# A change to a kernel

A Trainium2 kernel in raw Bass. Each change is traced through the code before it is run; then its result is given, and at the end why.

## The inputs

From the reference program:

~~~python
kernel_name = 'mk_decoder_preln_d2_seqx_r4_e06c68'
~~~

The reference program's inputs, by name, type and shape:

~~~text
x: float32 [16, 128, 256]
ctx_1024: float32 [16, 128, 256]
L0_attn_w_q: float32 [256, 1024]
L0_attn_w_k: float32 [256, 1024]
L0_attn_w_v: float32 [256, 1024]
L0_attn_w_u: float32 [1024, 256]
L0_attn_b_u: float32 [256]
L0_xattn_in_proj_w: float32 [768, 256]
L0_xattn_in_proj_b: float32 [768]
L0_xattn_out_proj_w: float32 [256, 256]
L0_xattn_out_proj_b: float32 [256]
L0_ffn_gamma: float32 [256]
L0_ffn_beta: float32 [256]
L0_ffn_w_q: float32 [2048, 256]
L0_ffn_keys: float32 [8, 64, 2, 128]
L0_ffn_key_in: float32 [4096, 256]
L0_ffn_key_out: float32 [4096, 256]
L1_attn_Wq: float32 [256, 256]
L1_attn_bq: float32 [256]
L1_attn_Wk: float32 [256, 256]
L1_attn_bk: float32 [256]
L1_attn_Wv: float32 [256, 256]
L1_attn_bv: float32 [256]
L1_attn_Wo: float32 [256, 256]
L1_attn_bo: float32 [256]
L1_attn_g: float32 [16]
L1_attn_Wg1: float32 [128, 256]
L1_attn_bg1: float32 [128]
L1_attn_Wg2: float32 [16, 128]
L1_attn_bg2: float32 [16]
L1_xattn_W: float32 [256, 256]
L1_xattn_b: float32 [256]
L1_ffn_gate_w: float32 [16, 256]
L1_ffn_expert_bias: float32 [16]
L1_ffn_w_gate: float32 [16, 256, 256]
L1_ffn_w_up: float32 [16, 256, 256]
L1_ffn_w_down: float32 [16, 256, 256]
L1_ffn_shared_gate_w: float32 [256, 256]
L1_ffn_shared_up_w: float32 [256, 256]
L1_ffn_shared_down_w: float32 [256, 256]
~~~

## The kernel

This version passes the check below. Parts that the changes do not touch are left out, as marked.

~~~python
import math
from contextlib import ExitStack
import concourse.bass as bass
from concourse import mybir
P = 128
D = 256
KD = D // P
NB = 16
PAIRS = NB // 2
NH = 16
UNITS = 8
LN_EPS = 1e-5
# ... lines 13 to 22 left out
    def __init__(self, sem, per):
        self.sem, self.per = sem, per
# ... lines 25 to 27 left out
    def __init__(self, sem, per=None, ahead=0):
        self.sem, self.per, self.ahead, self.i, self.k = sem, per, ahead, 0, 0
# ... lines 30 to 37 left out
class Scope:
    def __init__(self, nc, ctx, tag):
        self.nc, self.ctx, self.tag, self.sems, self.counted = nc, ctx, tag, [], []
    def sb(self, name, shape, dt=F32):
        return self.ctx.enter_context(self.nc.sbuf_tensor(f"{self.tag}_{name}", shape, dt))
    def ps(self, name, shape, dt=F32):
        return self.ctx.enter_context(self.nc.psum_tensor(f"{self.tag}_{name}", shape, dt))
    def sem(self, name):
        sem = self.ctx.enter_context(self.nc.semaphore(f"{self.tag}_{name}"))
        self.sems.append(sem)
        return sem
# ... lines 49 to 52 left out
        for sem in self.sems:
# ... lines 54 to 61 left out
    def __init__(self, s, x, name="ln", xn=None):
        self.x = x
        self.links = Chain(s.sem(f"{name}_links"), 2)
        self.stats = s.sb(f"{name}_stats", [P, 2, 6])
        self.mv = s.sb(f"{name}_mv", [P, 2, 2])
        self.var_eps = s.sb(f"{name}_var_eps", [P, 2])
        self.rstd = s.sb(f"{name}_rstd", [P, 2])
        self.power = s.sb(f"{name}_power", [P, 2])
        self.xn = s.sb(f"{name}_xn", [P, 2, D]) if xn is None else xn
        self.spare = s.sb(f"{name}_spare", [1, 1])
        self.var_ready = s.sem(f"{name}_var_ready")
        self.rstd_ready = s.sem(f"{name}_rstd_ready")
        self.xn_ready = s.sem(f"{name}_xn_ready")
        self.power_set = s.sem(f"{name}_power_set")
# ... lines 76 to 106 left out
    def transposed(self, pe, bank, ident, n, one=None):
# ... lines 108 to 114 left out
    def __init__(self, s, ident, mask, attnT, vector_copies):
        self.ident, self.mask, self.attnT, self.vector_copies = ident, mask, attnT, vector_copies
        self.links = Chain(s.sem("att_links"), UNITS, ahead=1)
        self.chunk_units = 2
        self.chunks = UNITS // self.chunk_units
        self.score_bank = [s.ps(f"score{n}", [P, 2, 512]) for n in range(2)]
        self.probT_bank = s.ps("probT_bank", [P, 512])
        self.out_bank = s.ps("out_bank", [P, 512])
        self.neg_max = s.sb("neg_max", [P, UNITS, 4])
        self.row_sum = s.sb("row_sum", [P, UNITS, 4])
        self.norm = s.sb("norm", [P, UNITS, 4])
        self.prob = s.sb("prob", [P, 4, 4, P])
        self.probT = s.sb("probT", [P, 2, 4 * P])
        self.scored = s.counting("scored", UNITS)
        self.max_ready = s.counting("max_ready", UNITS)
        self.exp_ready = s.counting("exp_ready", UNITS)
        self.normed = s.counting("normed", UNITS)
        self.transposed = s.counting("transposed", UNITS)
        self.probT_ready = s.counting("probT_ready", UNITS)
        self.weighted = s.counting("weighted", UNITS)
        self.out_ready = s.counting("out_ready", self.chunks + 1)
        self.part_links = Chain(s.sem("part_links"), self.chunks)
        self.parts_ready = s.counting("parts_ready", self.chunks)
        self.one = s.sb("one", [P, 1])
        self.one_set = s.sem("one_set")
        self.projected = s.sem("projected")
        self.bias_added = s.counting("bias_added", 1)
    def head_scores(self, n):
        return self.score_bank[n][:, :, 0:2 * P].rearrange("p a (t k) -> p a t k", t=2)
    def pe_scores(self, pe, i, u, par, qT, kT, first=False):
# ... lines 145 to 162 left out
    def act_exp(self, act, i, u, first=False):
# ... lines 164 to 201 left out
        self.pe_scores(pe, 0, 0, 0, qT, kT, first=True)
        self.pe_scores(pe, 0, 1, 0, qT, kT, first=True)
# ... lines 204 to 245 left out
        self.act_exp(act, 0, 0, first=True)
        self.act_exp(act, 0, 1, first=True)
# ... lines 248 to 281 left out
def stage_causal_attention(nc, x, ident, ident_bf, mask_bf, x_in, w_q, w_k, w_v, w_u, b_u, load_next):
    HD = 64
    HW = NH * HD
    MT = HW // P
    QK_SCALE = 1.0 / HD
# ... lines 287 to 290 left out
        w_nat = s.sb("w_nat", [P, 3, KD, HW])
        w = [s.sb(f"w_{part}", [P, 3, KD, HW], F32R) for part in ("high", "low")]
        wu_nat = w_nat[:, 0, :, :].rearrange("p k (t d) -> p (k t) d", d=D)
        wu = [s.sb(f"wu_{part}", [P, MT, D], F32R) for part in ("high", "low")]
        bu = s.sb("bu", [P, D])
        xnT = [s.sb(f"xnT_{part}", [P, KD, 2 * P], F32R) for part in ("high", "low")]
# ... lines 297 to 299 left out
        attnT = w_nat[:, 1, :, :].rearrange("p k (t q) -> p k t q", q=P)
        attn_parts = [s.sb(f"attnT_{part}", [P, 2, MT, P], F32R) for part in ("high", "low")]
        ln = LayerNorm(s, x)
        ring = Ring(s, SLOTS)
# ... lines 304 to 307 left out
        w_loaded = [s.sem(f"w_loaded{m}") for m in range(3)]
# ... lines 309 to 312 left out
        xn_high = s.counting("xn_high", 1)
# ... lines 314 to 493 left out
def split_product(pe, dst, left, right, first, last):
    for n, (a, b) in enumerate(((0, 0), (0, 1), (1, 0))):
        ins = pe.matmul(dst, left[a], right[b], start=first and n == 0, stop=last and n == 2)
    return ins
# ... lines 498 to 502 left out
class Ring:
    def __init__(self, s, slots):
        self.bank = [s.ps(f"ring{n}", [P, 512]) for n in range(2)]
        self.produced = [s.counting(f"produced{n}", (slots + 1 - n) // 2) for n in range(2)]
        self.emptied = [s.counting(f"emptied{n}", (slots + 1 - n) // 2) for n in range(2)]
# ... lines 508 to 512 left out
    def arrived(self, eng, n, r):
        eng.wait_ge(self.produced[r % 2].sem, self.produced[r % 2].at(n, r // 2 + 1))
        return self.bank[r % 2]
    def done(self, r):
        return self.emptied[r % 2].sem
# ... lines 518 to 521 left out
        for par in range(2):
            yield 2 * h + par, par
    for par in range(2):
# ... lines 525 to 529 left out
def exists(n):
    return not isinstance(n, int) or 0 <= n < PAIRS
# ... lines 532 to 534 left out
class Turner:
    def __init__(self, s, banks, ident, name="w"):
        self.banks, self.ident, self.jobs = banks, ident, []
        self.turned = [s.sem(f"{name}_turned{n}") for n in range(2)]
        self.copied = [s.sem(f"{name}_copied{n}") for n in range(2)]
        self.high_copied = s.sem(f"{name}_high_copied")
    def weight(self, w, wT, tiles):
        for k in range(KD):
            for t in range(0, tiles, 4):
                m = min(4, tiles - t)
                self.jobs.append(([w[:, t + j, k * P:(k + 1) * P] for j in range(m)], wT[:, k, t * P:(t + m) * P]))
    def turn(self, pe, n):
        blocks, _ = self.jobs[n]
        pe.wait_ge(self.copied[n % 2], n // 2)
        at = 0
        for b in blocks:
            rows = b.shape[0]
            last = pe.transpose(self.banks[n % 2][:, at:at + rows], b, self.ident[0:rows, 0:rows])
            at += rows
        last.then_inc(self.turned[n % 2], 1)
# ... lines 555 to 557 left out
    def _copy(self, eng, copy, parities):
        for n, (blocks, dst) in enumerate(self.jobs):
            parity = n % 2
            if parity in parities:
                eng.wait_ge(self.turned[parity], n // 2 + 1)
                cols = sum(b.shape[0] for b in blocks)
                copy(dst, self.banks[parity][:, 0:cols]).then_inc(self.copied[parity], 1)
    def all_on_act(self, act):
        self._copy(act, act.copy, (0, 1))
    def on_act(self, act):
        self._copy(act, act.copy, (0,))
    def on_dve(self, dve):
        self._copy(dve, dve.tensor_copy, (1,))
    def split_on_act(self, act):
        for n, (_, (high, _)) in enumerate(self.jobs):
            act.wait_ge(self.turned[n % 2], n // 2 + 1)
            act.copy(high, self.banks[n % 2][:, :]).then_inc(self.high_copied, 1)
    def split_on_dve(self, dve):
# ... lines 576 to 581 stand in the diff
def values_by_parity(dve, dst, src, bias, head_dim):
    for a in range(2):
        for b in range(2):
# ... lines 585 to 590 stand in the diff
        last = pe.matmul(dst, rows(k), w(k), start=(k == 0), stop=(k == KD - 1))
    return last
class TurnRing:
    def __init__(self, s, order, turns_before):
        self.order, self.turns_before = order, turns_before
        self.slot = {name: (bank, lead) for name, bank, lead in order}
        self.bank = [s.ps(f"ring{n}", [P, 512]) for n in range(2)]
        self.produced = [s.counting(f"produced{n}", 0) for n in range(2)]
        self.emptied = [s.counting(f"emptied{n}", 0) for n in range(2)]
    def _earlier(self, turn, name):
        bank, count = self.slot[name][0], 0
# ... lines 602 to 614 left out
        bank = self.slot[name][0]
# ... lines 616 to 619 left out
    def arrived(self, eng, i, name):
        bank = self.slot[name][0]
        eng.wait_ge(self.produced[bank].sem, self._count(i, 0, name) + 1)
        return self.bank[bank]
    def wait_filled(self, eng, i, name, ahead=0):
        eng.wait_ge(self.produced[self.slot[name][0]].sem, self._count(i, ahead, name) + 1)
    def done(self, name):
        return self.emptied[self.slot[name][0]].sem
    def wait_emptied(self, eng, i, name, ahead=0):
        bank = self.slot[name][0]
        eng.wait_ge(self.emptied[bank].sem, self._count(i, ahead, name) + 1)
class Shared:
    def __init__(self, s, name, words):
        self.WORDS = words
        self.words = s.sb(name, [P, words])
    def take(self, at, shape):
        n = math.prod(shape)
        assert at + n <= self.WORDS
        names = "abcd"[:len(shape)]
        sizes = {name: size for name, size in zip(names, shape)}
        return self.words[:, at:at + n].rearrange(f"p ({' '.join(names)}) -> p {' '.join(names)}", **sizes), at + n
class ChunkedInputs:
    N_LOADS = 7
    def __init__(self, shared, signals, ctx_in, w_in, b_in, w_out, b_out):
        self.ctx_in, self.w_in, self.b_in, self.w_out, self.b_out = ctx_in, w_in, b_in, w_out, b_out
        self.w_nat, at = shared.take(0, (8, D))
        self.ctx, at = shared.take(at, (2, D))
        self.bqk, at = shared.take(at, (2, KD))
        self.bv, at = shared.take(at, (P,))
        self.bo, at = shared.take(at, (D,))
        self.loaded = signals.sem("chunked_loaded")
        self.ctx_loaded = signals.sem("chunked_ctx_loaded")
    def load(self, sp):
        half = P // 2
        sp.dma_start(self.w_nat[:, 0:6, :], self.w_in.rearrange("(t p) n -> p t n", p=P)).then_inc(self.loaded, 16)
        sp.dma_start(self.w_nat[:, 6:8, :], self.w_out.rearrange("(t p) n -> p t n", p=P)).then_inc(self.loaded, 16)
# ... lines 656 to 664 left out
def stage_chunked_attention(nc, x, ident, head_mask, given, next_given):
    HD = D // NH
    CHUNK = P // 2
    NQ, NK, NV, NO = 0, D, 2 * D, 3 * D
    COUPLES = NH // 2
    QK_SCALE = 1.0 / 4.0
    with ExitStack() as ctx:
        s = Scope(nc, ctx, "x0")
        w_nat, bqk, bv, bo, ctx_sb = given.w_nat, given.bqk, given.bv, given.bo, given.ctx
        w_couples = s.sb("w_couples", [P, 2, D])
        wT = s.sb("wT", [P, KD, 8 * P])
# ... lines 676 to 679 left out
        xnT = s.sb("xnT", [P, KD, 2 * P])
# ... lines 681 to 688 left out
        attnT = s.sb("attnT", [P, 2, KD, P])
# ... lines 690 to 693 left out
        ring = TurnRing(s, (("keys", 0, 1), ("queries", 1, 1), ("xn", 1, 2), ("values", 0, 1), ("ctx", 1, 2)), 2)
        turner = Turner(s, ring.bank, ident)
# ... lines 696 to 709 left out
        turned = s.counting("turned", 4)
        copied = s.counting("copied", 4)
# ... lines 712 to 868 left out
        def _(act):
            def empty(i, name):
# ... lines 871 to 874 left out
                if name in ("xn", "ctx"):
                    dst = xnT if name == "xn" else ctxT
# ... lines 877 to 917 left out
        def _(dve):
            def shift(i, b):
# ... lines 920 to 925 left out
                dve.tensor_tensor(prob[:, :, :], by_head, top[:, :].unsqueeze(2).broadcast_to([P, NH, CHUNK]),
                                  ALU.subtract).then_inc(shifted.sem, 1)
# ... lines 928 to 939 left out
            def empty_values(i):
# ... lines 941 to 943 left out
                for a in range(2):
                    rows = slice(CHUNK * a, CHUNK * (a + 1))
# ... lines 946 to 950 left out
                last.then_inc(ring.done("values"), 1)
# ... lines 952 to 965 left out
            for i, _ in pairs_by_two(dve):
# ... lines 967 to 973 left out
                empty_values(i)
# ... lines 975 to 990 stand in the diff
        parity = s.sb("parity", [P, 2])
# ... lines 992 to 997 left out
        attnT = s.sb("attnT", [P, 2, KD, P])
# ... lines 999 to 1005 left out
        out = [s.ps(f"out{n}", [P, 512]) for n in range(2)]
# ... lines 1007 to 1012 stand in the diff
        static_exp = s.sem("static_exp")
# ... lines 1014 to 1033 left out
        def _(pool):
# ... lines 1035 to 1049 left out
            for i, par in pairs_by_two(pool):
                ln.root(pool, i + 3)
                add_bias(i)
                if exists(i + 2):
                    for b in range(2):
                        given.invert(pool, i + 2, ss[par], inv[par], b)
        @block.tensor
        def _(pe):
            pe.wait_ge(counts_begun, 1)
            def produce(i, name, par):
# ... lines 1060 to 1062 left out
                bank = ring.free(pe, i, name)
                if name == "xn":
# ... lines 1065 to 1076 stand in the diff
                        last = pe.matmul(bank[:, 2 * t:2 * t + 2],
                                         wg2_wide[:, 8 * t:8 * t + 8, :].rearrange("p h d -> p (h d)"), hsum[:, :],
# ... lines 1079 to 1087 stand in the diff
                    for b in range(2):
                        for t in range(KD):
                            last = pe.transpose(bank[:, (KD * b + t) * P:(KD * b + t + 1) * P],
                                                qk[par][:, b, at + t * P:at + (t + 1) * P], ident[:, :])
                last.then_inc(ring.filled(name), 1)
            def scores(n, b, first=False):
                for half in range(2):
                    u = 2 * b + half
                    if not first:
                        pe.wait_ge(exp_ready.sem, exp_ready.at(n, u - 1))
                    for t in range(KD):
                        for m in range(2):
                            rows = slice(64 * half + 32 * m, 64 * half + 32 * m + 32)
                            last = pe.matmul(score[half][:, m, t * 2 * P:(t + 1) * 2 * P], kT[rows, b, t, :],
                                             qM[rows, b, t, :, :].rearrange("p a q -> p (a q)"), start=True, stop=True,
# ... lines 1103 to 1113 left out
                                                 start=(a == 0), stop=(a == 1), skip_group_check=True)
                last.then_inc(weighted.sem, 1)
# ... lines 1116 to 1122 stand in the diff
            produce(-1, "hidden", 0)
            ring.wait_emptied(pe, -1, "xn")
# ... lines 1125 to 1130 left out
            scores(0, 0, first=True)
            for i, par in pairs_by_two(pe):
                produce(i, "xn", par)
# ... lines 1134 to 1137 left out
                if exists(i + 2):
                    ring.wait_emptied(pe, i, "xn")
# ... lines 1140 to 1153 left out
        def _(act):
            act.wait_ge(counts_begun, 1)
            def empty(i, name, n, par):
                if not exists(n):
# ... lines 1158 to 1164 stand in the diff
                                              bias=bg1[:, :], accum_out=hsum[:, b:b + 1])
                elif name == "logits":
# ... lines 1167 to 1173 left out
                last.then_inc(ring.done(name), 1)
            def exponentials(n, b, first=False):
# ... lines 1176 to 1182 left out
            def square(i, n, par, b):
                if not exists(n):
                    return
                ring.wait_emptied(act, i, f"qk{b}")
                given.square(act, n, qk[par], b)
            act.wait_ge(given.loaded, given.N_LOADS * 16)
# ... lines 1189 to 1208 left out
        def _(dve):
            dve.wait_ge(counts_begun, 1)
            def empty(i, name, n, par):
                if not exists(n):
                    return
                bank = ring.arrived(dve, i, name)
                if name in ("qk0", "qk1"):
                    last = dve.tensor_tensor(qk[par][:, int(name[2]), :], bank[:, :], bqk, ALU.add)
                elif name == "values":
                    last = values_by_parity(dve, v[par], bank, bv, HD)
# ... lines 1219 to 1224 stand in the diff
            def scale_heads(n, par, b):
                if not exists(n):
                    return
                dve.wait_ge(given.inverse_ready, 2 * n + b + 1)
                heads = qk[par][:, b, :].rearrange("p (h d) -> p h d", d=HD)
                dve.tensor_tensor(heads, heads, given.heads_of(inv[par], b).unsqueeze(2).broadcast_to([P, 2 * NH, HD]),
# ... lines 1231 to 1243 left out
            def normalise(i, b, par):
                dve.wait_ge(sum_inverted.sem, sum_inverted.at(i, b + 1))
                dve.wait_ge(gate_ready, i + 1)
                for t in range(KD):
                    last = dve.scalar_tensor_tensor(attnT[:, b, t, :], out[b][:, t * P:(t + 1) * P],
                                                    gate[par][:, t, b:b + 1], inv_sum[:, b, t, :], ALU.mult, ALU.mult)
                last.then_inc(normed.sem, 1)
            def add_residual(i, b):
                dve.wait_ge(projected.sem, projected.at(i, b + 1))
# ... lines 1253 to 1258 stand in the diff
                                                    AX.X, ALU.add))
            dve.tensor_scalar(parity[:, :], parity[:, :], 1.0 / 4.0, None, ALU.mult)
# ... lines 1261 to 1274 left out
            empty(-1, "values", 0, 0)
# ... lines 1276 to 1281 stand in the diff
                scale_heads(i + 1, 1 - par, 1)
# ... lines 1283 to 1293 left out
class LateInputs:
    NE = 16
    HID = 256
    BLOCK = 32
    LOADED = 16 * 3 * KD * (P // BLOCK)
    def __init__(self, s, ctx_in, w_in, b_in, gate_w, gate_b, s_gate, s_up, s_down, w_gate, w_up, w_down):
        self.ctx_in, self.w_in, self.b_in, self.gate_w, self.gate_b = ctx_in, w_in, b_in, gate_w, gate_b
        self.shared = (s_gate, s_up, s_down)
        self.first = [w[0:1, :, :] for w in (w_gate, w_up, w_down)]
        self.first_blocks = s.sb("first_blocks", [P, 3, KD, self.HID])
        self.blocks_loaded = s.sem("late_blocks_loaded")
        self.w_nat = s.sb("aligned_w", [P, 2, D])
        self.bias = s.sb("aligned_b", [P, KD])
        self.ctx_next = s.sb("ctx_next", [P, 2, D])
        self.ctx_all = s.sb("ctx_all", [P, NB, D])
        self.gw = s.sb("gw", [self.NE, D])
        self.gb_row = s.sb("gb_row", [1, self.NE])
        self.gate_bias = s.sb("gate_bias", [P, self.NE])
        self.experts_w = s.sb("experts_w", [P, 6, D])
        self.xnT = [s.sb(f"xnT_{part}", [P, KD, NB * P], F32R) for part in ("high", "low")]
        self.wT = [s.sb(f"wT0_{part}", [P, 3, KD, self.HID], F32R) for part in ("high", "low")]
        self.loaded = s.sem("late_loaded")
        self.ctx_loaded = s.sem("late_ctx_loaded")
        self.values_loaded = s.sem("late_values_loaded")
        self.gate_loaded = s.sem("late_gate_loaded")
        self.shared_loaded = s.sem("late_shared_loaded")
    def take_bank(self, s):
        self.route_bank = s.ps("route", [P, NB, 2, self.NE])
    def load_blocks(self, sp, dst, weights, loaded):
        n = self.BLOCK
        for m, w in enumerate(weights):
            blocks = w.rearrange("e (a i) (k b j) -> (e i) b k a j", i=n, k=KD, j=n)
# ... lines 1326 to 1329 left out
    def load(self, sp):
        pairs = self.ctx_in.rearrange("b t d -> t b d")
        sp.dma_start(self.w_nat[:, :, :], self.w_in.rearrange("(t p) n -> p t n", p=P)).then_inc(self.loaded, 16)
# ... lines 1333 to 1342 left out
def stage_aligned_attention(nc, x, ident, ones_row, late):
    SLOTS = 3
    NE = late.NE
    with ExitStack() as ctx:
        s = Scope(nc, ctx, "x1")
        w_nat, bias, ctx_next, ctx_all = late.w_nat, late.bias, late.ctx_next, late.ctx_all
# ... lines 1349 to 1351 left out
        xnT = s.sb("xnT", [P, KD, 2 * P])
# ... lines 1353 to 1360 left out
        ring = Ring(s, SLOTS)
# ... lines 1362 to 1374 left out
        turned = s.counting("turned", 1)
# ... lines 1376 to 1578 left out
        def _(dve):
# ... lines 1580 to 1591 left out
            def remainder_next(n):
# ... lines 1593 to 1595 left out
                high, low = (part[:, :, n * 2 * P:(n + 1) * 2 * P] for part in late.xnT)
# ... lines 1597 to 1634 left out
            for m, bank in enumerate(shared_banks):
                dve.wait_ge(shared_high, m + 1)
                high, low = (w[:, m, :, :].rearrange("p k n -> p (k n)") for w in late.wT)
                dve.tensor_tensor(low, bank[:, :], high, ALU.subtract).then_inc(shared_low, 1)
            remainder_next(PAIRS - 1)
class GatedInputs:
# ... lines 1641 to 1663 stand in the diff
        self.w_loaded = s.sem("gated_w_loaded")
        self.loaded = s.sem("gated_loaded")
        self.power_set = s.sem("gated_power_set")
        self.squared = s.sem("gated_squared")
        self.squares_ready = s.sem("gated_squares_ready")
        self.inverse_ready = s.sem("gated_inverse_ready")
# ... lines 1670 to 1678 stand in the diff
        for dst, b in zip((self.bg2, self.g_row), self.by_head):
            by_row = b.rearrange("(t j) -> j t", t=KD)
            for j in range(8):
                sp.dma_start(dst[HD * j:HD * (j + 1), :], by_row[j:j + 1, :].broadcast_to([HD, KD]),
                             allow_slow_non_contiguous=True).then_inc(loaded, 16)
        sp.dma_start(self.bg1[:, :], self.b_g1.rearrange("(p a) -> p a", a=1)).then_inc(loaded, 16)
    @staticmethod
    def heads_of(sums, b):
        return sums[:, 2 * NH * b:2 * NH * (b + 1)]
    def invert(self, pool, n, ss, inv, b):
        pool.wait_ge(self.squares_ready, 2 * n + b + 1)
        pool.tensor_tensor(self.heads_of(inv, b), self.heads_of(ss, b), self.heads_of(self.inv_power, b), ALU.pow) \
            .then_inc(self.inverse_ready, 1)
    def square(self, act, n, qk, b):
        if not (isinstance(n, int) and n == 0):
            act.wait_ge(self.squares_ready, 2 * n - 1 + b)
        act.activation(self.sq[:, b, :], qk[:, b, :], ACT.Square).then_inc(self.squared, 1)
# ... lines 1696 to 1703 left out
class KeyInputs:
    H, NK, R, SPLIT, PIECES = 8, 64, 32, 28, 8
    LOADED = 16 * (3 + PIECES + 2 * PIECES)
    LOW_WORDS = KD * (SPLIT * P + 2 * H * NK)
# ... lines 1708 to 1712 left out
    def __init__(self, nc, ctx, signals, low_parts, gamma, beta, w_q, keys, key_in, key_out):
        self.gamma, self.beta, self.w_q, self.keys, self.key_in, self.key_out = gamma, beta, w_q, keys, key_in, key_out
        s = Scope(nc, ctx, "f")
        self.gel = s.sb("gel", [P, self.R, 2 * P])
        kiT_low, fused_low = low_parts
        self.kiT = [s.sb("kiT_high", [P, KD, self.SPLIT, P], F32R), kiT_low]
        self.kiT_rest = s.sb("kiT_rest", [P, KD, self.R - self.SPLIT, P])
        self.fused = [s.sb("fused_high", [P, KD, 2 * self.H * self.NK], F32R), fused_low]
        self.bn_scale, self.bn_shift = s.sb("bn_scale", [P, KD]), s.sb("bn_shift", [P, KD])
        self.end_of_preparation = ctx.enter_context(ExitStack())
        p = Scope(nc, self.end_of_preparation, "fp")
        self.wq_nat = p.sb("wq_nat", [P, 2 * self.H, D])
        self.keys_nat = p.sb("keys_nat", [self.NK, self.H, 2, P])
        self.gamma_col, self.beta_col = p.sb("gamma_col", [P, KD]), p.sb("beta_col", [P, KD])
        self.loaded = signals.sem("keys_loaded")
    def load_first(self, sp):
        sp.dma_start(self.keys_nat[:, :, :, :], self.keys.rearrange("h n a w -> n h a w")).then_inc(self.loaded, 16)
        for dst, src in ((self.gamma_col, self.gamma), (self.beta_col, self.beta)):
            sp.dma_start(dst[:, :], src.rearrange("(k p) -> p k", p=P), allow_slow_non_contiguous=True).then_inc(self.loaded, 16)
    def load_piece(self, sp, c):
        jobs, rows = 2 * self.H // self.PIECES, self.R // self.PIECES
        sp.dma_start(self.wq_nat[:, jobs * c:jobs * (c + 1), :],
                     self.w_q.rearrange("(j p) d -> p j d", p=P)[:, jobs * c:jobs * (c + 1), :]).then_inc(self.loaded, 16)
        by_half = self.key_in.rearrange("(i r b) d -> b i r d", r=self.R, b=2)
        for b in range(2):
            sp.dma_start(self.gel[b * self.NK:(b + 1) * self.NK, rows * c:rows * (c + 1), :],
                         by_half[b][:, rows * c:rows * (c + 1), :]).then_inc(self.loaded, 16)
def stage_product_keys(nc, x, ident, given, shared, gated):
    H, NK, TOP = 8, 64, 8
    KW = P
    R = NK // 2
    SPLIT = 28
    PICKS = H * TOP
    TOKENS = NB * P
    HALF = P // 2
# ... lines 1748 to 1750 left out
    with ExitStack() as ctx:
# ... lines 1752 to 1757 left out
        h_pair, taken = shared.take(0, (KD, 2 * P))
        h_loaded = s.sem("h_loaded")
        with ExitStack() as prep_ctx:
# ... lines 1761 to 1767 left out
            xn = [p.sb(f"xn{n}", [P, 2, D]) for n in range(2)]
# ... lines 1769 to 1900 left out
            def _(dve):
# ... lines 1902 to 1937 left out
                dve.wait_ge(given.loaded, given.LOADED)
# ... lines 1939 to 1945 left out
        xb, taken = shared.take(taken, (KD, 2 * P))
# ... lines 1947 to 1949 left out
        sums, taken = shared.take(taken, (H, TOP, TOP))
        codes, taken = shared.take(taken, (3, 2, PICKS))
        xb_pair = [s.sb(f"xb_pair_{part}", [P, KD, 2 * P], F32R) for part in ("high", "low")]
        hT_pair = [s.sb(f"hT_pair_{part}", [P, KD, 2 * P], F32R) for part in ("high", "low")]
        spare = s.sb("spare", [1, 1])
        ints = s.sb("ints", [P, P], mybir.dt.int32)
        best, taken = shared.take(taken, (2, H, TOP))
        best_key = s.sb("best_key", [P, 2, H, TOP], U32)
        pick, taken = shared.take(taken, (H, TOP))
# ... lines 1959 to 1961 left out
        high = s.sb("high", [P, 2, PICKS], U32)
        weight, taken = shared.take(taken, (H, TOP))
# ... lines 1964 to 1969 left out
        sim_bank = [s.ps(f"sim{n}", [P, 512]) for n in range(2)]
# ... lines 1971 to 1998 left out
        TURN_AT, SIMS_AT, SECOND_AT = 0, 2, (23, 24, 26, 28)
# ... lines 2000 to 2010 stand in the diff
        gated_qk_emptied = s.sem("gated_qk_emptied")
        block = s.block()
        @block.sync
        def _(sp):
            for b in range(2):
                sp.dma_start(ko[b * NK:(b + 1) * NK, :, :],
                             given.key_out.rearrange("(i r b) d -> b i r d", r=R, b=2)[b]).then_inc(kept, 16)
# ... lines 2018 to 2021 left out
            gated.load(sp)
            sp.wait_ge(h_loaded, 16 * PAIRS)
        @block.gpsimd
        def _(pool):
            def xb_remainder(i):
                if exists(i):
                    pool.wait_ge(xb_high, i + 1)
                    pool.tensor_tensor(xb_pair[1][:, :, :], xb[:, :, :], xb_pair[0][:, :, :], ALU.subtract).then_inc(xb_low, 1)
            def pair_remainder(i):
                if exists(i):
# ... lines 2032 to 2034 left out
                    pool.tensor_tensor(hT_pair[1][:, :, :], h_pair[:, :, :], hT_pair[0][:, :, :],
                                       ALU.subtract).then_inc(h_low, 1)
# ... lines 2037 to 2046 left out
            pool.memset(gated.inv_power, -0.5).then_inc(gated.power_set, 1)
            pool.wait_ge(gated.power_set, 1)
# ... lines 2049 to 2054 left out
        def batch_norm(act, n):
# ... lines 2056 to 2063 left out
            act.copy(xb_pair[0][:, :, :], xb[:, :, :]).then_inc(xb_high, 1)
        def round_pair(act, n):
            if exists(n):
                act.copy(hT_pair[0][:, :, :], h_pair[:, :, :]).then_inc(h_high, 1)
# ... lines 2068 to 2070 left out
        def _(pe):
# ... lines 2072 to 2097 left out
            for i in pairs_but_last(pe):
                def activations(u):
                    q = u % 2
                    pe.wait_ge(act_used[q].sem, act_used[q].at(i, u // 2))
                    for j in range(2):
                        for k in range(KD):
                            dst, r = act_bank[q][:, j * 2 * P:(j + 1) * 2 * P], rows_of(u) + j
# ... lines 2105 to 2115 left out
                def weight_group(t, m):
# ... lines 2117 to 2124 left out
                    for j in range(GT):
                        for part in range(2):
                            for q in range(2):
                                rows = slice(q * HALF, (q + 1) * HALF)
# ... lines 2129 to 2143 left out
                def second_weights(r):
# ... lines 2145 to 2148 left out
                    if not exists(i + 1) and r in JOBS_AT:
                        if r == JOBS_AT[0]:
                            pe.wait_ge(gated.w_loaded, 16 * gated.N_WEIGHTS)
                            pe.wait_ge(sims_used.sem, sims_used.at(NB, 0))
                        turner.turn(pe, JOBS_AT.index(r))
                def gated_queries_and_keys(r):
                    if exists(i + 1):
                        return
                    if r == XN_AT:
                        turner.wait_all(pe)
                        gated.ln.transposed(pe, sim_bank[1], ident, 0).then_inc(gated_xn_turned, 1)
# ... lines 2160 to 2167 stand in the diff
                    if u == TURN_AT:
                        turn_codes(i, 0)
# ... lines 2170 to 2180 left out
        def _(act):
            def exponentials(i, t):
# ... lines 2183 to 2186 left out
                act.activation(weight[:, :, :], weight[:, :, :], ACT.Exp).then_inc(weight_exp, 1)
# ... lines 2188 to 2190 left out
            for i in pairs_but_last(act):
# ... lines 2192 to 2198 left out
                        act.wait_ge(sims_ready, 2 * i + 2)
                        batch_norm(act, i + 1)
# ... lines 2201 to 2209 stand in the diff
        @block.vector
        def _(dve):
            def choose(chain, i, t):
# ... lines 2213 to 2217 left out
                for ax in range(2):
                    for h in range(H):
                        last = dve.max(best[:, ax, h, :], sim_bank[ax][:, h * NK:(h + 1) * NK])
# ... lines 2221 to 2234 left out
                dve.tensor_tensor(weight[:, :, :], pick[:, :, :], pick[:, :, 0:1].broadcast_to([P, H, TOP]),
                                  ALU.subtract).then_inc(weight_in, 1)
# ... lines 2237 to 2297 left out
            def one_hot(chain, i, t):
# ... lines 2299 to 2303 left out
                turned = turn_bank[:, 0:3 * P].rearrange("p (m a t) -> p m a t", m=3, a=2)
# ... lines 2305 to 2343 left out
            def empty_queries_and_keys(b):
                dve.wait_ge(gated_qk_made, b + 1)
                dve.tensor_tensor(gated.qk[:, b, :], sim_bank[b][:, :], gated.bqk, ALU.add).then_inc(gated_qk_emptied, 1)
# ... lines 2347 to 2351 left out
            for i in pairs_but_last(dve):
                links.begin(i)
                if not exists(i + 1):
                    gated.ln.statistics(dve, 0)
                one_hot(links, i, 0)
                choose(links, i, 1)
                apply_weights(i, 0, lambda m: weigh(links, i, 1) if m == 0 else None)
# ... lines 2359 to 2368 stand in the diff
                    gated.sum_squares(dve, 0, gated.ss, 0)
                    empty_queries_and_keys(1)
                    gated.ln.statistics(dve, 2)
                    gated.sum_squares(dve, 0, gated.ss, 1)
# ... lines 2373 to 2375 left out
                if exists(i + 1):
                    links.end()
def stage_experts(nc, x, ident, late, w_gate, w_up, w_down, out, stored):
    NE = 16
    TOP = 8
    ROUTE_SCALE = 2.826
    HID = 256
# ... lines 2383 to 2387 left out
    with ExitStack() as ctx:
        s = Scope(nc, ctx, "m")
        gate_bias, xnT, route_bank = late.gate_bias, late.xnT, late.route_bank
# ... lines 2391 to 2398 left out
        wT = [late.wT, [s.sb(f"wT1_{part}", [P, 3, KD, HID], F32R) for part in ("high", "low")]]
        silu = s.sb("silu", [P, 2, GROUP])
        act_up = s.sb("act_up", [P, 2, GROUP])
        hidden = [s.sb(f"hidden_{part}", [P, 2, 2, GROUP], F32R) for part in ("high", "low")]
# ... lines 2403 to 2408 left out
        w_loaded = [s.sem("w_loaded"), late.blocks_loaded]
# ... lines 2410 to 2425 left out
        def _(sp):
            for done in (w_turned, w_high, w_low):
                sp.sem_inc(done.sem, 3)
# ... lines 2429 to 2454 left out
        def expert_on_pe(pe, e, par, last_one=False):
# ... lines 2456 to 2518 left out
        def _(dve):
            def copy_weights(e, par, m):
                wait(dve, w_high, e, m + 1)
                high, low = (w[:, m, :, :] for w in wT[par])
# ... lines 2523 to 2556 left out
            def expert_on_dve(e, par, last_one=False):
                def add(g):
                    for n in range(2):
                        wait(dve, y_ready[n], e, g + 1)
                        for t in range(2):
                            tile = 4 * g + 2 * n + t
                            weight = combine[:, tile, bass.ds(e, 1)] if not isinstance(e, int) else combine[:, tile, e:e + 1]
# ... lines 2564 to 2566 left out
                def remainder(g, m):
                    wait(dve, high_ready[m], e, g + 1)
                    dve.tensor_tensor(hidden[1][:, g % 2, m, :], act_up[:, m, :], hidden[0][:, g % 2, m, :],
                                      ALU.subtract).then_inc(low_ready[m].sem, 1)
# ... lines 2571 to 2616 left out
def decoder(nc, out, a):
    with ExitStack() as ctx:
# ... lines 2619 to 2626 left out
        shared = Shared(s, "shared", 3072)
        chunked = ChunkedInputs(shared, s, a["ctx_1024"], a["L0_xattn_in_proj_w"], a["L0_xattn_in_proj_b"],
                                a["L0_xattn_out_proj_w"], a["L0_xattn_out_proj_b"])
        stage_constants(nc, ident, ident_bf, causal_bf, head_mask, ones_row)
# ... lines 2631 to 2638 stand in the diff
            product_keys = KeyInputs(nc, keys_ctx, s, low_parts, a["L0_ffn_gamma"], a["L0_ffn_beta"], a["L0_ffn_w_q"], a["L0_ffn_keys"],
                                     a["L0_ffn_key_in"], a["L0_ffn_key_out"])
            stage_chunked_attention(nc, x, ident, head_mask, chunked, product_keys)
            stage_product_keys(nc, x, ident, product_keys, shared, gated)
# ... lines 2643 to 2645 left out
        stage_gated_attention(nc, x, ident, head_mask, gated, late.load)
# ... lines 2647 to 2671 left out
~~~

## The check

Each version is built for the chip and then run in the instruction-level simulator with its race detector on. The run must end, and the outputs must be finite and agree with the reference within bounds. A version can fail by a data race, a semaphore race, a deadlock, NaN or inf, wrong values, a read of memory that it has not written, or a refusal by the build. The simulator fills memory that was never written with NaN and refuses most reads of bytes that still belong to an earlier tile.

## Change 1, to the kernel above

~~~diff
--- before.py
+++ after.py
@@ -576,6 +576,19 @@
         for n, (_, (high, low)) in enumerate(self.jobs):
             dve.wait_ge(self.high_copied, n + 1)
             dve.tensor_tensor(low, self.banks[n % 2][:, :], high, ALU.subtract).then_inc(self.copied[n % 2], 1)
+    def first_split_on_act(self, act, n_split):
+        for n, (blocks, dst) in enumerate(self.jobs):
+            act.wait_ge(self.turned[n % 2], n // 2 + 1)
+            cols = sum(b.shape[0] for b in blocks)
+            if n < n_split:
+                act.copy(dst[0], self.banks[n % 2][:, 0:cols]).then_inc(self.high_copied, 1)
+            else:
+                act.copy(dst, self.banks[n % 2][:, 0:cols]).then_inc(self.copied[n % 2], 1)
+    def first_split_on_dve(self, dve, n_split):
+        for n, (blocks, (high, low)) in enumerate(self.jobs[:n_split]):
+            cols = sum(b.shape[0] for b in blocks)
+            dve.wait_ge(self.high_copied, n + 1)
+            dve.tensor_tensor(low, self.banks[n % 2][:, 0:cols], high, ALU.subtract).then_inc(self.copied[n % 2], 1)
     def wait_all(self, pe):
         for parity in range(2):
             pe.wait_ge(self.copied[parity], len(self.jobs[parity::2]))
@@ -585,6 +598,11 @@
             out, value, bias_heads = (ap.rearrange("p (h a d) -> p h a d", a=2, d=head_dim)[:, :, a, :]
                                       for ap in (dst[:, b, a, :], src[:, b * D:(b + 1) * D], bias[:, :]))
             last = dve.tensor_tensor(out, value, bias_heads, ALU.add)
+    return last
+def split_token_major(pe, dst, parts, rows, w, columns):
+    for k in range(KD):
+        last = split_product(pe, dst, [part[:, k, rows] for part in parts], [part[:, k, columns] for part in w],
+                             k == 0, k == KD - 1)
     return last
 def token_major(pe, dst, rows, w):
     for k in range(KD):
@@ -975,16 +993,16 @@
                 add_residual(i, 1)
 def stage_gated_attention(nc, x, ident, head_mask, given, load_next):
     HD, GH = given.HD, given.GH
-    NQ, NV, NO, NG = 0, 2 * D, 3 * D, 4 * D
+    QK, VALUES, HIDDEN = slice(0, 2 * D), slice(2 * D, 3 * D), slice(3 * D, 3 * D + GH)
     BATCHES = 4
     with ExitStack() as ctx:
         s = Scope(nc, ctx, "a1")
-        wT, wg2T = given.wT, given.wg2T
+        w_in, w_out, wg2T = given.w_in, given.w_out, given.wg2T
         wg2_wide = s.sb("wg2_wide", [P, NH, HD])
         bqk, bv, bo = given.bqk, given.bv, given.bo
         bg1, bg2, g_row = given.bg1, given.bg2, given.g_row
         bg2_neg = s.sb("bg2_neg", [P, KD])
-        xnT = [given.xnT, s.sb("xnT1", [P, KD, 2 * P])]
+        xnT = [given.xnT, [s.sb(f"xnT1_{part}", [P, KD, 2 * P], F32R) for part in ("high", "low")]]
         qk = [given.qk, s.sb("qk1", [P, 2, 2 * D])]
         ss = [given.ss, s.sb("ss1", [P, 2 * 2 * NH])]
         inv = [given.inv, s.sb("inv1", [P, 2 * 2 * NH])]
@@ -1007,6 +1025,7 @@
         ln = given.ln
         ring = TurnRing(s, (("xn", 0, 2), ("hidden", 1, 1), ("qk0", 0, 2), ("logits", 1, 1), ("qk1", 0, 2),
                             ("turn_q", 1, 1), ("turn_k", 0, 1), ("values", 1, 1)), 1)
+        xn_high = s.sem("xn_high")
         v_zeroed = s.sem("v_zeroed")
         masks_cut = s.sem("masks_cut")
         masks_set = s.sem("masks_set")
@@ -1065,12 +1084,11 @@
                     last = ln.transposed(pe, bank, ident, n)
                 elif name in ("qk0", "qk1"):
                     b = int(name[2])
-                    last = token_major(pe, bank[:, :], lambda k: xnT[par][:, k, b * P:(b + 1) * P],
-                                       lambda k: wT[:, k, NQ:NQ + 2 * D])
+                    last = split_token_major(pe, bank[:, :], xnT[par], slice(b * P, (b + 1) * P), w_in, QK)
                 elif name == "hidden":
                     for k in range(KD):
-                        last = pe.matmul(bank[:, 0:2 * P], wT[:, k, NG:NG + GH], xnT[par][:, k, :],
-                                         start=(k == 0), stop=(k == KD - 1))
+                        last = split_product(pe, bank[:, 0:2 * P], [part[:, k, HIDDEN] for part in w_in],
+                                             [part[:, k, :] for part in xnT[par]], k == 0, k == KD - 1)
                 elif name == "logits":
                     ring.wait_emptied(pe, i, "hidden")
                     for t in range(KD):
@@ -1079,9 +1097,8 @@
                                          start=True, stop=True)
                 elif name == "values":
                     for b in range(2):
-                        last = token_major(pe, bank[:, b * D:(b + 1) * D],
-                                           lambda k: xnT[par][:, k, b * P:(b + 1) * P],
-                                           lambda k: wT[:, k, NV:NV + D])
+                        last = split_token_major(pe, bank[:, b * D:(b + 1) * D], xnT[par], slice(b * P, (b + 1) * P), w_in,
+                                                 VALUES)
                 else:
                     pe.wait_ge(scaled, 2 * n + 2)
                     at = 0 if name == "turn_q" else D
@@ -1116,7 +1133,7 @@
             def project(i, b):
                 pe.wait_ge(normed.sem, normed.at(i, b + 1))
                 for t in range(KD):
-                    last = pe.matmul(out[b][:, 0:D], attnT[:, b, t, :], wT[:, t, NO:NO + D], start=(t == 0),
+                    last = pe.matmul(out[b][:, 0:D], attnT[:, b, t, :], w_out[:, t, :], start=(t == 0),
                                      stop=(t == KD - 1), skip_group_check=True)
                 last.then_inc(projected.sem, 1)
             produce(-1, "xn", 1)
@@ -1158,7 +1175,8 @@
                     return
                 bank = ring.arrived(act, i, name)
                 if name == "xn":
-                    last = act.copy(xnT[par][:, :, :].rearrange("p k t -> p (k t)"), bank[:, :])
+                    act.copy(xnT[par][0][:, :, :].rearrange("p k t -> p (k t)"), bank[:, :]).then_inc(xn_high, 1)
+                    return
                 elif name == "hidden":
                     for b in range(2):
                         last = act.activation(gelu[:, b * P:(b + 1) * P], bank[:, b * P:(b + 1) * P], ACT.Gelu,
@@ -1219,6 +1237,14 @@
                 else:
                     last = dve.tensor_copy(kT[:, :, :, :].rearrange("p b k t -> p (b k t)"), bank[:, :])
                 last.then_inc(ring.done(name), 1)
+            def xn_remainder(n, i, par):
+                if not exists(n):
+                    return
+                bank = ring.arrived(dve, i, "xn")
+                dve.wait_ge(xn_high, n)
+                dve.tensor_tensor(xnT[par][1][:, :, :].rearrange("p k t -> p (k t)"), bank[:, :],
+                                  xnT[par][0][:, :, :].rearrange("p k t -> p (k t)"), ALU.subtract) \
+                    .then_inc(ring.done("xn"), 1)
             def sum_squares(n, par, b):
                 if exists(n):
                     given.sum_squares(dve, n, ss[par], b)
@@ -1253,6 +1279,7 @@
                 dve.wait_ge(bias_added, i + 1)
                 tile = x[:, bass.ds(2 * i + b, 1), :].rearrange("p a d -> p (a d)")
                 dve.tensor_tensor(tile, out[b][:, 0:D], tile, ALU.add).then_inc(residual[b].sem, 1)
+            xn_remainder(1, -1, 1)
             dve.wait_ge(given.loaded, given.N_LOADS * 16)
             dve.tensor_copy(wg2_wide[:, :, :], wg2T.unsqueeze(2).broadcast_to([P, NH, HD]))
             first_links.link(dve, dve.tensor_reduce(parity[:, :], head_mask[:, :].rearrange("p (r a) -> p a r", a=2),
@@ -1276,6 +1303,7 @@
             for i, par in pairs_by_two(dve):
                 ln.statistics(dve, i + 3)
                 scale_heads(i + 1, 1 - par, 0)
+                xn_remainder(i + 2, i, par)
                 invert_sums(i, 0)
                 empty(i, "qk0", i + 2, par)
                 normalise(i, 0, par)
@@ -1641,23 +1669,28 @@
     HD, GH = D // NH, P
     NORM_EPS2 = 1e-24
     N_WEIGHTS, N_LOADS = 6, 4 + 2 * 8 + 1
-    def __init__(self, memory, s, x, w_q, b_q, w_k, b_k, w_v, b_v, w_o, b_o, g_in, w_g1, b_g1, w_g2, b_g2):
+    IN_TILES = 7
+    WORDS = 9 * D + P + KD * D + NH + KD * P * 2 + 4 * D + 2 * 2 * NH
+    def __init__(self, s, x, w_q, b_q, w_k, b_k, w_v, b_v, w_o, b_o, g_in, w_g1, b_g1, w_g2, b_g2):
         self.weights, self.w_g1, self.w_g2 = (w_q, w_k, w_v, w_o), w_g1, w_g2
         self.row_inputs, self.by_head, self.b_g1 = (b_q, b_k, b_v, b_o), (b_g2, g_in), b_g1
+        self.w_in = [s.sb(f"gated_w_in_{part}", [P, KD, self.IN_TILES * P], F32R) for part in ("high", "low")]
+        self.xnT = [s.sb(f"gated_xnT_{part}", [P, KD, 2 * P], F32R) for part in ("high", "low")]
+        memory = Shared(s, "gated", self.WORDS)
         self.w_nat, taken = memory.take(0, (9, D))
-        self.wT, taken = memory.take(taken, (KD, 9 * P))
         wg2, taken = memory.take(taken, (self.GH,))
         self.wg2 = wg2[0:NH, :]
+        self.qk, later = memory.take(0, (2, 2 * D))
+        self.sq, later = memory.take(later, (2, 2 * D))
+        self.ss, later = memory.take(later, (2 * 2 * NH,))
+        self.inv, later = memory.take(later, (2 * 2 * NH,))
+        assert later <= taken
+        self.w_out, taken = memory.take(taken, (KD, D))
         self.wg2T, taken = memory.take(taken, (NH,))
-        self.qk, taken = memory.take(taken, (2, 2 * D))
-        self.sq, taken = memory.take(taken, (2, 2 * D))
-        self.xnT, taken = memory.take(taken, (KD, 2 * P))
         xn, taken = memory.take(taken, (2, D))
         self.bqk, taken = memory.take(taken, (2 * D,))
         self.bv, taken = memory.take(taken, (D,))
         self.bo, taken = memory.take(taken, (D,))
-        self.ss, taken = memory.take(taken, (2 * 2 * NH,))
-        self.inv, taken = memory.take(taken, (2 * 2 * NH,))
         self.inv_power, taken = memory.take(taken, (2 * 2 * NH,))
         self.bg1, self.bg2, self.g_row = s.sb("bg1", [P, 1]), s.sb("bg2", [P, KD]), s.sb("g_row", [P, KD])
         self.ln = LayerNorm(s, x, "gated_ln", xn)
@@ -1670,9 +1703,9 @@
         self.square_links = Chain(s.sem("gated_square_links"), 2)
     def load(self, sp):
         w_loaded, loaded, HD = self.w_loaded, self.loaded, self.HD
-        for n, w in enumerate(self.weights):
-            sp.dma_start(self.w_nat[:, 2 * n:2 * n + 2, :], w.rearrange("(t p) n -> p t n", p=P)).then_inc(w_loaded, 16)
-        sp.dma_start(self.w_nat[:, 8, :], self.w_g1).then_inc(w_loaded, 16)
+        for n, w in zip((0, 2, 4, 7), self.weights):
+            sp.dma_start(self.w_nat[:, n:n + 2, :], w.rearrange("(t p) n -> p t n", p=P)).then_inc(w_loaded, 16)
+        sp.dma_start(self.w_nat[:, 6, :], self.w_g1).then_inc(w_loaded, 16)
         sp.dma_start(self.wg2, self.w_g2).then_inc(w_loaded, 16)
         for dst, b in zip((self.bqk[:, 0:D], self.bqk[:, D:2 * D], self.bv, self.bo), self.row_inputs):
             sp.dma_start(dst, on_all_partitions(b)).then_inc(loaded, 16)
@@ -2000,11 +2033,18 @@
         first_links = Chain(s.sem("first_links"))
         links = Chain(s.sem("links"), 2 * (PICK_LINKS + HOT_LINKS))
         turner = Turner(s, sim_bank, ident, "gated")
-        turner.weight(gated.w_nat, gated.wT, 9)
+        for k in range(KD):
+            for first, end in ((0, 4), (4, gated.IN_TILES)):
+                turner.jobs.append(([gated.w_nat[:, tile, k * P:(k + 1) * P] for tile in range(first, end)],
+                                    [part[:, k, first * P:end * P] for part in gated.w_in]))
+        SPLIT_JOBS = len(turner.jobs)
+        for k in range(KD):
+            turner.jobs.append(([gated.w_nat[:, gated.IN_TILES + j, k * P:(k + 1) * P] for j in range(KD)], gated.w_out[:, k, :]))
         turner.jobs.append(([gated.wg2], gated.wg2T))
         JOBS = len(turner.jobs)
-        JOBS_AT = tuple(range(8, 8 + 2 * JOBS, 2))
-        XN_AT, QK_AT = 0, (4, 9)
+        JOBS_AT = tuple(range(9, 9 + 2 * JOBS, 2))
+        XN_AT, QK_AT = 0, (7, 12)
+        gated_xn_high = s.sem("gated_xn_high")
         gated_xn_turned = s.sem("gated_xn_turned")
         gated_xn_copied = s.sem("gated_xn_copied")
         gated_qk_made = s.sem("gated_qk_made")
@@ -2160,8 +2200,8 @@
                     if r in QK_AT:
                         b = QK_AT.index(r)
                         pe.wait_ge(gated_xn_copied, 1)
-                        token_major(pe, sim_bank[b][:, :], lambda k: gated.xnT[:, k, b * P:(b + 1) * P],
-                                    lambda k: gated.wT[:, k, 0:2 * D]).then_inc(gated_qk_made, 1)
+                        split_token_major(pe, sim_bank[b][:, :], gated.xnT, slice(b * P, (b + 1) * P), gated.w_in,
+                                          slice(0, 2 * D)).then_inc(gated_qk_made, 1)
                 pe.wait_ge(h_low, i + 1)
                 for u in range(16):
                     activations(u)
@@ -2201,9 +2241,9 @@
                 exponentials(i, 1)
                 round_pair(act, i + 1)
                 exponentials(i + 1, 0)
-            turner.all_on_act(act)
+            turner.first_split_on_act(act, SPLIT_JOBS)
             act.wait_ge(gated_xn_turned, 1)
-            act.copy(gated.xnT.rearrange("p k t -> p (k t)"), sim_bank[1][:, :]).then_inc(gated_xn_copied, 1)
+            act.copy(gated.xnT[0][:, :, :].rearrange("p k t -> p (k t)"), sim_bank[1][:, :]).then_inc(gated_xn_high, 1)
             for b in range(2):
                 act.wait_ge(gated_qk_emptied, b + 1)
                 gated.square(act, 0, gated.qk, b)
@@ -2359,10 +2399,15 @@
                 one_hot(links, i, 1)
                 if not exists(i + 1):
                     gated.ln.apply(dve, 0)
+                    turner.first_split_on_dve(dve, SPLIT_JOBS)
                 apply_weights(i, 1)
                 residual(i, 0)
                 if not exists(i + 1):
                     gated.ln.statistics(dve, 1)
+                    dve.wait_ge(gated_xn_high, 1)
+                    dve.tensor_tensor(gated.xnT[1][:, :, :].rearrange("p k t -> p (k t)"), sim_bank[1][:, :],
+                                      gated.xnT[0][:, :, :].rearrange("p k t -> p (k t)"), ALU.subtract) \
+                        .then_inc(gated_xn_copied, 1)
                     dve.wait_ge(gated.loaded, 16 * gated.N_LOADS)
                     empty_queries_and_keys(0)
                     gated.ln.apply(dve, 1)
@@ -2631,8 +2676,7 @@
         stage_causal_attention(nc, x, ident, ident_bf, causal_bf, a["x"], a["L0_attn_w_q"], a["L0_attn_w_k"],
                                a["L0_attn_w_v"], a["L0_attn_w_u"], a["L0_attn_b_u"], chunked.load)
         low_parts = KeyInputs.low_parts(nc)
-        gated_memory = Shared(s, "gated", KeyInputs.LOW_WORDS)
-        gated = GatedInputs(gated_memory, s, x, a["L1_attn_Wq"], a["L1_attn_bq"], a["L1_attn_Wk"], a["L1_attn_bk"],
+        gated = GatedInputs(s, x, a["L1_attn_Wq"], a["L1_attn_bq"], a["L1_attn_Wk"], a["L1_attn_bk"],
                             a["L1_attn_Wv"], a["L1_attn_bv"], a["L1_attn_Wo"], a["L1_attn_bo"], a["L1_attn_g"],
                             a["L1_attn_Wg1"], a["L1_attn_bg1"], a["L1_attn_Wg2"], a["L1_attn_bg2"])
         with ExitStack() as keys_ctx:
~~~

### Trace

1. The diff, hunk by hunk.
   - `Turner` gains `first_split_on_act` and `first_split_on_dve` (`turned`, `high_copied`, `copied`).
   - `split_token_major` is new.
   - The gated stage uses `w_in`, `w_out` and column slices, a high/low pair for `xnT1`, and a new semaphore `xn_high`.
   - qk, hidden and values become split products; the projection reads `w_out`.
   - The xn bank is emptied by ACT (high part) and then DVE (`xn_remainder`), and DVE now increments `ring.done("xn")`.
   - `GatedInputs` gets its own layout: `qk`, `sq`, `ss`, `inv` lie over `w_nat`.
   - The load order becomes tiles 0, 2, 4, 7 and 6.
   - In product keys: new turner jobs, `JOBS_AT` from 9, `QK_AT` (7, 12), `gated_xn_high`, and calls on ACT and DVE.
   - `gated_memory` of `LOW_WORDS` is removed.

2. Does the layout fit `WORDS`? 9*256 + 128 + 512 + 16 + 512 + 1024 + 64 = 4560. The takes end at 2304, 2432, 2944 (`w_out`), 2960, 3472 (xn), 3984, 4240, 4496 and 4560. It fits exactly. The overlay ends at 1024, 2048, 2112 and 2176; the assert needs at most 2432 and holds.

3. Tile numbers. `zip((0, 2, 4, 7), weights)` puts q in 0-1, k in 2-3, v in 4-5, o in 7-8, and `w_nat[:, 6, :]` holds g1. The jobs write `first * P:end * P`, that is columns 0:512 and 512:896. QK = 0:512, VALUES = 512:768, HIDDEN = 768:896, matching `IN_TILES * P` = 896. `w_out[:, k, :]` receives tiles 7 and 8, 256 columns. Each name has its writer.

4. Turner counts. Jobs 0-3 are split, 4 and 5 are `w_out`, 6 is `wg2` (16 rows, 16 columns), so JOBS = 7. In `first_split_on_act`, n < 4 increments `high_copied`; n = 4, 5, 6 increment `copied`. `copied[0]` receives jobs 0 and 2 from DVE, then 4 and 6 from ACT; `copied[1]` receives 1 and 3 from DVE, 5 from ACT. `turn(4)` waits `copied[0]` >= 2, so both DVE increments precede job 4's. Could an ACT increment stand in for a DVE one? Job 4's copy waits `turned[0]` >= 3, which follows that wait. `wait_all` wants 4 and 3, which are the sums.

5. The bank during a split: ACT reads it, then DVE waits `high_copied` >= n+1, subtracts and increments `copied`; PE reuses it only after `pe.wait_ge(self.copied[n % 2], n // 2)`. ACT's copy of job n+1 and DVE's read of job n use different banks, so the same-bank collision that the Trainium skill's PSUM page warns about is excluded.

6. Could the DVE part deadlock with PE? DVE calls it after `one_hot(links, i, 1)` and before `apply_weights(i, 1)`. PE turns at r = 9, 11, ..., 21 inside `second_weights`; job 2 at r = 13 waits for DVE's job 0. `SECOND_AT` begins at 23, and if those are the second tile's weight groups, DVE passes its split before it needs them. `TURN_AT` is 0, which puts the first tile's code turn before r = 9. Lines 2145 to 2148 are left out, so the placement is not proved. The last turn at 21 is below 23.

7. Overlay timing: may `qk` be written while `w_nat` is still read? `empty_queries_and_keys(0)` waits `gated_qk_made` >= 1, issued by PE after `turner.wait_all(pe)` at `XN_AT`. All transposes have then been copied out. `sq` follows `gated_qk_emptied`, `ss` follows `sq`, and `inv` waits `squares_ready`. `wg2` at 2304:2432 is not overlaid.

8. The xn hand-over in product keys. PE transposes into `sim_bank[1]`; ACT copies high and increments `gated_xn_high`; DVE waits for it, subtracts and increments `gated_xn_copied`; PE at r = 7 waits for that, and at r = 12 writes `sim_bank[1]` over a bank both have read. DVE reaches this after `residual(i, 0)` and `statistics(dve, 1)`; neither needs the queries and keys, so the chain has no cycle in the printed lines.

9. The gated loop. ACT empties xn for n = 1, 2, 3, ..., so copy n brings `xn_high` to n. DVE waits `xn_high` >= n: 1 for `xn_remainder(1, -1, 1)`, 2 at i = 0, 7 at i = 5. `exists(n)` stops n = 8 and 9 on both sides. One increment of `ring.done("xn")` per turn remains, now from DVE, and PE's `ring.wait_emptied(pe, i, "xn")` orders it before the next fill of bank 0.

10. DVE neighbours: `scale_heads(i + 1, 1 - par, 0)` waits on Pool's inversion from an earlier turn, then the remainder, then `empty(i, "qk0", ...)`. PE fills qk0 after xn is emptied, so the order agrees. Overwriting `xnT[par]`: PE's reads for pair i precede `produce(i, "xn", par)` in its queue, and the Trainium skill's TensorE page says matmuls complete in order, so ACT's wait on the fill covers them.

11. Legality: `w_in` and `xnT` are F32R, both operands of each split matmul are F32R; `attnT` and `w_out` are both F32. Each subtract has one PSUM input. qk fills 512 columns, one bank. In `values`, the two b halves run one after another, as before.

12. `low_parts`. `Shared(s, "gated", KeyInputs.LOW_WORDS)` held 2*(3584+1024) = 9216 words, which suggests that `low_parts(nc)` names bytes later given to the gated memory. The new large tensors take 2*1792 + 2*512 + 4560 = 9168 words, 48 fewer. Could `bg1`, `stats` or even `gel` now fall on the tail of `fused_low`? Small tensors (1+2+2+12+4+2+2+2+1 = 28 words unpadded) follow. Unpadded the sum is 9196, 20 words short; with 32-byte padding it is 9248 and `gel` lies clear, but `stats` may lie on the tail. `gated.ln.statistics(dve, 0)` opens the last pair, so a PE read of `fused_low` could be beside it. Lines 1708 to 1712 and the allocator's padding are not visible, so this stays open and is not a shown fault.

13. Weighing. The counts, slices, overlays and both new hand-overs close. The riskiest printed access, DVE's write of `qk` over `w_nat`, is closed by `turner.wait_all(pe)` before `gated_qk_made`. What is left is the 48-word shortfall of step 12, which would show as a data race, and the unseen placement in step 6. The forecast is a pass, with real doubt.

Verdict before the run: it passes the check (chance of passing: 62 in 100).

### Result

The version failed with a data race.

~~~text
RaceCondition: Single-core race (core 0)
READ(f_fused_low) without proper synchronization with prior op WRITE(g_gated_ln_stats) which is DVE instruction #2007, but this READ is only synchronized with DVE instructions through #2006.
Prior Instruction I-7193 : DVE BNStats out=[dt.float32@g_gated_ln_stats_set:[[12, 128], [1, 6]]] in=[dt.float32@g_x_set:[[4608, 128], [1, 256]]] 
Current Instruction I-5774 :  PE Matmult out=[dt.float32@f_sim1_set:[[512, 128], [1, 512]]] in=[dt.float32r@f_fused_low_set+1536:[[2048, 128], [1, 512]], dt.float32r@f_xb_pair_high_set+384:[[512, 128], [1, 128]]] start_tensor_calc=False stop_tensor_calc=False tile_size=(128, 128) tile_position=(0, 0) 
~~~

## Trying a fix

Step 12 found this: `g_gated_ln_stats` lies on the tail of `f_fused_low`, so DVE #2007 (BNStats) writes bytes PE still reads for `f_sim1`. The 9168 large words must again reach `LOW_WORDS`, 9216, before any small tensor; 48 spare words in `memory` supply that, clearing `mv` too.

~~~diff
--- before.py
+++ after.py
@@ -1677,5 +1677,6 @@
         self.w_in = [s.sb(f"gated_w_in_{part}", [P, KD, self.IN_TILES * P], F32R) for part in ("high", "low")]
         self.xnT = [s.sb(f"gated_xnT_{part}", [P, KD, 2 * P], F32R) for part in ("high", "low")]
-        memory = Shared(s, "gated", self.WORDS)
+        split_words = 2 * KD * (self.IN_TILES * P + 2 * P)
+        memory = Shared(s, "gated", max(self.WORDS, KeyInputs.LOW_WORDS - split_words))
         self.w_nat, taken = memory.take(0, (9, D))
         wg2, taken = memory.take(taken, (self.GH,))
~~~

The split tensors take 4608 words and `memory` now 4608, so `stats` and its neighbours start past 9216, as in the passing kernel. The 192 added bytes bring the footprint back to the old one, though `xnT1` is larger in the later stage. An ordering fault in left-out lines, or the turn placement of step 6, could still show; the counts printed close, so a pass is likely. Chance of passing: 85 in 100.

The patched version passed the check.

The run confirms that with 4608 words of memory the race is gone and no second fault shows in the simulator; the patched version was not run on a chip. This cures the fault: the small tensors move off the live bytes, with no added wait. It gives up 48 words that hold no data. The try says that step 12 found this, but step 12 only called it possible; the message showed it. The body of `low_parts` stays unprinted, and `max` takes its second arm, 4608, since its first, 4560, is the smaller. No other printed place needs mending.

## Why change 1 failed

The rule is that a tensor on the bytes of the low key parts may be written only after PE's last read of those bytes. The LayerNorm's `stats` is written without such an order, so it must not lie on those bytes; in both passing versions the large gated tensors allocated before it fill the space up to `LOW_WORDS`. The layout is read from the removed `Shared` line, the message and the repair, since the body of `low_parts` is left out. Before the change, that one `Shared` held all 9216 words, so the LayerNorm's small tensors began beyond the key weights.

A chip could be harmed: statistics could replace key weights still needed (not run), and the Trainium skill's overview calls unsynced access to the same memory a real hazard.

The trace in hindsight. Step 12 reached the place and then let it go: "so this stays open and is not a shown fault". It made the answer hang on padding without placing `stats` itself.

Unpadded, `stats` spans words 9173 to 9185. With 32-byte padding it spans 9192 to 9204. Both lie below 9216, so padding decides whether `gel` is clear, not whether `stats` is. The removed `KeyInputs.LOW_WORDS` argument and the allocation order in `GatedInputs.__init__` were printed.

Step 12 even named `gated.ln.statistics(dve, 0)` and a PE read of `fused_low` beside it. Step 13 then reduced this to "real doubt" and forecast a pass.

The sums in step 12 (9168, 48, 28, 9196, 9248) recount correctly, and step 2 rightly found that the takes fit `WORDS`. However, that check says nothing about the space `WORDS` had to fill; the patched version makes up exactly that difference.

To carry over. When a change splits or shrinks a buffer that stood exactly over another stage's live bytes, sum the replacements against the old size and place each following tensor in the shortfall under every plausible padding. Then check whether its first write is ordered after the last read of the old bytes.
